# A change to a kernel

A Trainium2 kernel in raw Bass for eight cores. Each change is traced through the code before it is run; then its result is given, and at the end why.

## The inputs

From the reference program:

~~~python
kernel_name = 'mk_adaln_d1_jaxref_2048_075c8a'
~~~

The reference program's inputs, by name, type and shape, before any split over the cores:

~~~text
L0_attn_x: float32 [4, 2048, 2048]
L0_attn_wq: float32 [2048, 2048]
L0_attn_wk: float32 [2048, 2048]
L0_attn_wv: float32 [2048, 2048]
L0_attn_wo: float32 [2048, 2048]
L0_ffn_w1: float32 [8192, 2048]
L0_ffn_w2: float32 [8192, 2048]
L0_ffn_w3: float32 [2048, 8192]
L0_c: float32 [4, 2048]
L0_wmod: float32 [2048, 12288]
~~~

## The kernel

This version passes the check below. Parts that the changes do not touch are left out, as marked.

~~~python
import math
from contextlib import ExitStack
import numpy as np
import concourse.bass as bass
import concourse.mybir as mybir
from concourse.bass_utils import run_bass_kernel_spmd
F32 = mybir.dt.float32
BF16 = mybir.dt.bfloat16
AF = mybir.ActivationFunctionType
ALU = mybir.AluOpType
AX = mybir.AxisListType
B, T, D, NH, HD = 4, 2048, 2048, 16, 128
DFF = 8192
NKC = D // 128
NFC = DFF // 128
OWN = 1024
NTT = OWN // 128
SCALE_S = 1.0 / math.sqrt(HD)
MAGIC = 12582912.0
MODV = (2, 4, 3, 5)
# ... lines 21 to 28 left out
NU = NH * NTT
def unit_items(u):
    h, i = u // 8, u % 8
    if h < 12:
        g = h // 4 + 1
        p = [("K", h + 1, t) for t in range(4)] + [("Q", h + 1, t) for t in range(2)]
        p += [("V", g, 4 * (h % 4) + t) for t in range(4)]
        place = {0: (0, 1), 1: (2, "a"), 2: (3, "m0"), 3: (4, "a"),
                 4: (5, 6), 5: (7, "a"), 6: (8, "m1"), 7: (9, "a")}[i]
    elif h < 15:
        p = [("K", h + 1, t) for t in range(4)] + [("Q", h + 1, t) for t in range(2)]
        place = {0: (0, None), 1: (1, "a"), 2: (2, "m0"), 3: (None, "a"),
                 4: (3, None), 5: (4, "a"), 6: (5, "m1"), 7: (None, "a")}[i]
    else:
        p = []
        place = {0: (None, None), 1: (None, "a"), 2: ("m0", None), 3: (None, "a"),
                 4: (None, None), 5: (None, "a"), 6: ("m1", None), 7: (None, "a")}[i]
    out = []
    for w in place:
        if w is None or (w == "a" and u < 3):
            out.append(None)
        elif w == "a":
            out.append(("AV", (u - 3) // 2, 0))
        elif w == "m0" or w == "m1":
            out.append(("M", 2 * h + (w == "m1"), 0))
        else:
            out.append(p[w])
    return out
# ... lines 57 to 86 left out
ABS_AT = [range(9 * u // 4, min(256, 9 * (u + 1) // 4)) for u in range(NU)]
ON_DVE = [n % 9 in (1, 4, 7) for n in range(256)]
ABS_CNT = [sum(1 for m in range(n + 1) if ON_DVE[m] == ON_DVE[n]) for n in range(256)]
NABS_D = sum(ON_DVE)
NABS = 256 - NABS_D
def build(nc):
# ... lines 93 to 101 left out
    w1_d = nc.dram_tensor("w1", [NFC, 128, NKC * 128], F32, kind="ExternalInput").ap()
    w2_d = nc.dram_tensor("w2", [NFC, 128, NKC * 128], F32, kind="ExternalInput").ap()
# ... lines 104 to 107 left out
    row_d = nc.dram_tensor("modrow", [4, D], F32, kind="Internal").ap()
# ... lines 109 to 113 left out
    def sb(name, shape, dtype, kb):
        return nc.alloc_sbuf_tensor_at(name, shape, dtype, offset=base + int(kb * 1024)).ap()
# ... lines 116 to 124 left out
    cst = sb("cst", [128, 4], F32, 4.09375)
    st = sb("st", [128, 24], F32, 4.125)
    mv = sb("mv", [128, 4], F32, 4.25)
# ... lines 128 to 131 left out
    rws = sb("rws", [128, 4], F32, 4.40625)
    tk = sb("tk", [128, 16], F32, 4.4375)
# ... lines 134 to 138 left out
    qsb = sb("qsb", [128, 2 * OWN], BF16, 77)
# ... lines 140 to 163 left out
    ysb = sb("ysb", [128, NH * OWN], BF16, 5)
    wob = [sb("wo0", [128, NKC * 512], BF16, 113), sb("wo1", [128, NKC * 512], BF16, 81),
           sb("wo2", [128, NKC * 512], BF16, 37), sb("wo3", [128, NKC * 512], BF16, 53)]
    xres = sb("xres", [128, 2 * 2048], F32, 97)
    atmp = sb("atmp", [128, 1024], F32, 129)
    h2b = [sb("h2a", [128, 2048], F32, 181), sb("h2b", [128, 2048], F32, 69)]
    qtb = [sb("qta", [128, 2048], BF16, 77), sb("qtb", [128, 2048], BF16, 197)]
    gab = sb("gab", [128, 2048], F32, 189)
    cbb = sb("cbb", [128, 2048], F32, 165)
    sbb = sb("sbb", [128, 2048], F32, 173)
# ... lines 174 to 179 stand in the diff
    du1 = sb("du1", [128, 1024], F32, 201)
    mxb = sb("mxb", [128, 1024], BF16, 205)
    dgb = sb("dgb", [128, 1024], F32, 157)
    sbc = sb("sbc", [128, 1024], F32, 133)
    qt3 = [sb("qt3%d" % i, [128, 1024], F32, kb) for i, kb in enumerate((137, 153, 141, 181))]
    gbb = sb("gbb", [128, 2048], F32, 145)
# ... lines 186 to 190 left out
    PA = nc.alloc_psum_tensor("PA", [128, 2048], F32).ap()
    PB = nc.alloc_psum_tensor("PB", [128, 1024], F32).ap()
    PC = nc.alloc_psum_tensor("PC", [128, 1024], F32).ap()
    stack = ExitStack()
    def sem(name):
        return stack.enter_context(nc.semaphore(name))
    def sems(name, n):
        return [sem("%s%d" % (name, i)) for i in range(n)]
    ld_small, x_ld, mod_ld = sem("ld_small"), sems("x_ld", 4), sems("mod_ld", 4)
    wv_ld, wr_ld, abs_ld = sem("wv_ld"), sems("wr_ld", 5), sems("abs_ld", 4)
    wo_ld, row_st, y_st, y_ld = sems("wo_ld", 4), sem("row_st"), sems("y_st", 2), sem("y_ld")
# ... lines 202 to 214 stand in the diff
    v_bd, v_qt, v_q3, v_acc, v_out = sem("v_bd"), sem("v_qt"), sem("v_q3"), sem("v_acc"), sem("v_out")
    a_m3, a_q3 = sem("a_m3"), sem("a_q3")
    a_rope, a_silu, a_std, a_ln, a_exp = (
        sem("a_rope"), sem("a_silu"), sem("a_std"), sem("a_ln"), sem("a_exp"))
    a_abs, a_std2, a_qs, a_sq2 = sem("a_abs"), sem("a_std2"), sem("a_qs"), sem("a_sq2")
    a_rt, a_qm, a_q12, a_mg, a_su, a_sqh, a_bd = (
        sem("a_rt"), sem("a_qm"), sem("a_q12"), sem("a_mg"), sem("a_su"), sem("a_sqh"), sem("a_bd"))
    p_sq, p_init = sem("p_sq"), sem("p_init")
    pe_mod, pe_ln, pe_g, pe_s, pe_t = (
        sem("pe_mod"), sem("pe_ln"), sem("pe_g"), sem("pe_s"), sem("pe_t"))
    pe_ws, pe_wo, pe_qt, pe_du, pe_f, pe_bd = (
        sem("pe_ws"), sem("pe_wo"), sem("pe_qt"), sem("pe_du"), sem("pe_f"), sem("pe_bd"))
    pe_f2, pe_acc = sem("pe_f2"), sem("pe_acc")
    def part(t, i, n):
        return t[:, i * n:(i + 1) * n]
# ... lines 230 to 234 left out
    q123 = q12.rearrange("p (k s) -> p k s", k=NKC)
    U1 = [PA[:, 0:1024], PB[:, :]]
    U2 = [PA[:, 1024:2048], PC[:, :]]
    ACC = [part(PA, i, 512) for i in range(4)] + [part(PB, i, 512) for i in range(2)] + G
    w1f = w1_d.rearrange("a p n -> (a p n)")
    w2f = w2_d.rearrange("a p n -> (a p n)")
# ... lines 241 to 246 left out
        for it in items:
            n = INDEX[it]
            need[n % 2] = max(need[n % 2], FREED[n])
        return need
    def chunk(n):
# ... lines 252 to 258 stand in the diff
        e.dma_start(out=idf[:, :], in_=eye_d[:, :]).then_inc(ld_small, 16)
        for half in range(2):
            e.dma_start(out=rp[half][:, :], in_=pos_d[0:1, half * 1024:(half + 1) * 1024].broadcast_to(
                (64, 1024))).then_inc(ld_small, 16)
        for t in range(4):
# ... lines 264 to 277 left out
        for u in range(NU):
            for n in ABS_AT[u]:
                if n + 4 < 256:
                    e.wait_ge(v_abs if ON_DVE[n] else a_abs, ABS_CNT[n])
# ... lines 282 to 294 left out
            if u == 122:
                e.wait_ge(v_norm, 121)
                e.wait_ge(row_st, 64 * 3)
                e.dma_start(out=gab[:, :],
                            in_=row_d[0:1, :].broadcast_to((128, D))).then_inc(ga_ld, 16)
            if u in (118, 120, 124):
# ... lines 301 to 304 left out
                e.dma_start(out=ysb[:, h0 * OWN:h1 * OWN].rearrange("p (h t) -> p h t", h=h1 - h0),
                            in_=y_d[h0:h1, :, :].rearrange("h p t -> p h t")).then_inc(y_ld, 16)
        e.wait_ge(pe_g, DONE[("AV", 63, 0)])
        e.dma_start(out=part(xres, 0, 2048), in_=x_d[0:128, :]).then_inc(xr_ld[0], 16)
        e.wait_ge(a_abs, NABS)
        e.wait_ge(v_abs, NABS_D)
        e.dma_start(out=cbb[:, :], in_=row_d[1:2, :].broadcast_to((128, D))).then_inc(cs_ld, 16)
# ... lines 312 to 344 stand in the diff
        for tau in range(128):
            load_tile(tau)
        def load_x2(m):
            dgq, tt = m // 8, m % 8
            e.dma_start(out=xo[tt][:, :],
# ... lines 350 to 356 left out
        for j in range(64):
            load_tile(128 + j)
            if j == 4:
                e.wait_ge(pe_f, 256)
                e.wait_ge(row_st, 64 * 4)
                e.dma_start(out=gbb[:, :],
                            in_=row_d[3:4, :].broadcast_to((128, D))).then_inc(gb_ld, 16)
# ... lines 364 to 374 left out
        for tt in range(8):
            store_out(24 + tt)
        for tt in range(8):
            e.wait_ge(out_st[tt], 16 * 4)
    def gpsimd_program(e):
# ... lines 380 to 384 left out
        def load_piece(n):
# ... lines 386 to 388 left out
            if kind == "m":
                v, kc = MODV[i // 16] - 2, i % 16
                src = wmr_d[kc * 128:(kc + 1) * 128, v * D:(v + 1) * D]
# ... lines 392 to 404 left out
        def rotate(kind, h, t):
# ... lines 406 to 409 left out
            dst = part(ksb, h % 2, T) if kind == "K" else part(qsb, h % 2, OWN)
# ... lines 411 to 413 left out
            e.tensor_tensor(out=rt2[0:32, :], in0=src[32:64, :], in1=sinT[32:64, cs],
                            op=ALU.mult).then_inc(p_rot)
            e.tensor_tensor(out=rt2[32:64, :], in0=src[0:32, :], in1=sinT[0:32, cs],
                            op=ALU.mult).then_inc(p_rot)
            e.wait_ge(p_rot, 3 * m + 2)
            e.tensor_tensor(out=src[0:64, :], in0=src[0:64, :], in1=cosT[:, cs],
                            op=ALU.mult).then_inc(p_rot)
            e.tensor_copy(out=dst[64:128, cs], in_=src[64:128, :])
            e.wait_ge(p_rot, 3 * m + 3)
            e.tensor_tensor(out=dst[0:64, cs], in0=src[0:64, :], in1=rt2[:, :],
                            op=ALU.add).then_inc(p_kq)
# ... lines 425 to 452 left out
        e.wait_ge(a_qs, NTT)
        e.memset(sqacc[:, :], 0.0).then_inc(p_init)
        e.wait_ge(p_init, 1)
        for f in range(NFC):
# ... lines 457 to 459 left out
            e.tensor_tensor(out=sqacc[:, :], in0=sqacc[:, :], in1=ubuf[:, :],
                            op=ALU.add).then_inc(p_sq)
    def vector_program(e):
# ... lines 463 to 472 left out
        e.tensor_tensor(out=hl2[:, :, 1], in0=cvec[:, NKC:2 * NKC], in1=hl2[:, :, 0],
                        op=ALU.subtract).then_inc(v_hl)
# ... lines 475 to 479 left out
        for q in range(4):
# ... lines 481 to 486 left out
            e.tensor_scalar(out=rn[:, :], in0=ra[:, :], scalar1=R2PI, scalar2=MAGIC,
                            op0=ALU.mult, op1=ALU.add).then_inc(v_rope)
# ... lines 489 to 493 left out
            e.scalar_tensor_tensor(out=rr[:, :], in0=rn[:, :], scalar=-CW1, in1=ra[:, :],
                                   op0=ALU.mult, op1=ALU.add).then_inc(v_rope)
            for i, cw in enumerate((CW2, CW3)):
                e.wait_ge(v_rope, n + 4 + i)
                e.scalar_tensor_tensor(out=rr[:, :], in0=rn[:, :], scalar=-cw, in1=rr[:, :],
                                       op0=ALU.mult, op1=ALU.add).then_inc(v_rope)
# ... lines 500 to 504 left out
            else:
                e.tensor_scalar(out=ra[:, :], in0=rr[:, :], scalar1=-PI_F, scalar2=CW1,
                                op0=ALU.is_lt, op1=ALU.mult).then_inc(v_rope)
                e.wait_ge(v_rope, n + 7)
                e.tensor_tensor(out=rr[:, :], in0=rr[:, :], in1=ra[:, :], op=ALU.add).then_inc(v_rope)
            e.wait_ge(v_rope, n + 8)
            e.tensor_scalar(out=ra[:, :], in0=rr[:, :], scalar1=PI_F, scalar2=-CW1,
                            op0=ALU.is_gt, op1=ALU.mult).then_inc(v_rope)
            e.wait_ge(v_rope, n + 9)
            e.tensor_tensor(out=rr[:, :], in0=rr[:, :], in1=ra[:, :], op=ALU.add).then_inc(v_rope)
# ... lines 515 to 517 left out
        def ln_evict(m):
            tg, kp = m // 8, m % 8
            e.wait_ge(pe_ln, m + 1)
            for kc in (2 * kp, 2 * kp + 1):
                e.tensor_scalar(out=h_sb[:, kc * T + tg * 512:kc * T + (tg + 1) * 512],
                                in0=part(LNB[m % 6], kc % 2, 512), scalar1=modc[:, kc:kc + 1],
                                scalar2=modc[:, 16 + kc:17 + kc], op0=ALU.mult,
                                op1=ALU.add).then_inc(v_ln)
# ... lines 526 to 534 left out
        def ln_means(tg):
# ... lines 536 to 539 left out
            for q in range(4):
                e.bn_aggr(out=mv4[:, 2 * q:2 * q + 2], in_=part(st4, q, 24)).then_inc(v_ag)
        def ln_scales(tg):
# ... lines 543 to 547 left out
            e.scalar_tensor_tensor(out=ln4[:, 8:12], in0=mv4.rearrange("p (q t) -> p q t", t=2)[:, :, 0],
                                   scalar=-1.0, in1=ln4[:, 4:8], op0=ALU.mult,
                                   op1=ALU.mult).then_inc(v_rs)
            e.wait_ge(v_rs, 2 * tg + 2)
        def ln_apply(t):
# ... lines 553 to 555 left out
            e.tensor_scalar(out=xh[t % 6], in0=part(xrg, q, 2048), scalar1=ln4[:, 4 + q:5 + q],
                            scalar2=ln4[:, 8 + q:9 + q], op0=ALU.mult, op1=ALU.add).then_inc(v_xh)
# ... lines 558 to 566 left out
        e.tensor_reduce(out=modc[:, :], in_=G[0][:, 0:64].rearrange("p (n t) -> p n t", t=2),
                        axis=AX.X, op=ALU.add).then_inc(v_ca)
# ... lines 569 to 578 left out
        def add_row(i):
# ... lines 580 to 588 left out
            e.tensor_tensor(out=modacc[:, :], in0=G[n % 2], in1=modacc[:, :],
                            op=ALU.add).then_inc(g_free[n % 2])
            if i % 8 == 7:
                e.wait_ge(g_free[n % 2], FREED[n])
                if v == 0 or v == 3:
                    ng = 4 if v else 0
                    e.tensor_scalar(out=modt[:, :], in0=modacc[:, :], scalar1=0.0, scalar2=2.0,
                                    op0=ALU.is_ge, op1=ALU.mult).then_inc(v_gate)
# ... lines 597 to 599 left out
                    e.tensor_tensor(out=modacc[:, :], in0=modacc[:, :], in1=modt[:, :],
                                    op=ALU.mult).then_inc(v_gate)
# ... lines 602 to 605 left out
                    e.tensor_tensor(out=modacc[:, :], in0=modacc[:, :], in1=modt[:, :],
                                    op=ALU.mult).then_inc(v_row)
# ... lines 608 to 613 left out
        def copy_t(u):
            for hf in range(2):
                e.wait_ge(pe_t, 2 * u + hf + 1)
                e.tensor_copy(out=ptr4[:, 8 * hf:8 * hf + 8, u % 4 * 128:(u % 4 + 1) * 128],
                              in_=TB[hf].rearrange("p (k s) -> p k s", k=8)).then_inc(v_tc)
        def abs_sum(n):
            e.wait_ge(abs_ld[n % 4], 16 * (n // 4 + 1))
            e.tensor_reduce(out=accw[:, n:n + 1], in_=part(absr, n % 4, 1024), axis=AX.X,
                            op=ALU.add, apply_absolute_value=True).then_inc(v_abs)
        for u in range(NU):
            e.wait_ge(pe_s, u + 1)
            e.tensor_reduce(out=nm[:, u % 4:u % 4 + 1], in_=PA[:, :], axis=AX.X, op=ALU.max,
                            negate=True).then_inc(v_max)
            e.wait_ge(v_max, u + 1)
            e.tensor_scalar_mul(out=nm[:, 4 + u % 4:5 + u % 4], in0=nm[:, u % 4:u % 4 + 1],
# ... lines 629 to 646 stand in the diff
        e.tensor_reduce(out=wss[:, 0:2], in_=accw[:, 0:256].rearrange("p (w n) -> p w n", w=2),
                        axis=AX.X, op=ALU.add).then_inc(v_ws)
        def residual(tt, c):
            xt = part(xres, tt % 2, 2048)
            if c == 0:
                e.wait_ge(xr_ld[tt % 2], 16 * (tt // 2 + 1))
            e.wait_ge(pe_wo, 4 * tt + 2 * c + 2)
            if tt or c:
                e.wait_ge(v_x2, 2 * tt + c)
            e.tensor_tensor(out=atmp[:, :], in0=part(PA, c, 1024), in1=part(gab, c, 1024),
                            op=ALU.mult).then_inc(v_ev)
# ... lines 658 to 682 stand in the diff
            e.wait_ge(v_h2, 2 * tt + 1)
            e.scalar_tensor_tensor(out=h2, in0=h2, scalar=mv[:, 3:4], in1=sbb[:, :],
                                   op0=ALU.mult, op1=ALU.add).then_inc(v_h2)
            e.wait_ge(v_h2, 2 * tt + 2)
            if tt:
                e.wait_ge(v_tk, 6 * tt)
            e.tensor_reduce(out=tk[:, 1:2], in_=h2, axis=AX.X, op=ALU.max,
                            apply_absolute_value=True).then_inc(v_mx2)
        def token_scale(tt):
            n = 6 * tt
            if tt == 0:
                e.wait_ge(pe_ws, 1)
                e.tensor_scalar(out=wsm[:, 0:2], in0=G[0][:, 0:2], scalar1=1.0 / (DFF * D),
                                scalar2=1e-5, op0=ALU.mult, op1=ALU.max).then_inc(v_ws)
                e.wait_ge(v_ws, 2)
                e.reciprocal(out=rws[:, 0:2], in_=wsm[:, 0:2]).then_inc(v_ws)
            e.wait_ge(a_rt, tt + 1)
            e.reciprocal(out=tk[:, 3:4], in_=tk[:, 2:3]).then_inc(v_tk)
            e.wait_ge(v_mx2, tt + 1)
            e.wait_ge(v_tk, n + 1)
            e.tensor_scalar(out=tk[:, 4:5], in0=tk[:, 1:2], scalar1=tk[:, 3:4], scalar2=1e-5,
                            op0=ALU.mult, op1=ALU.max).then_inc(v_tk)
            e.wait_ge(v_tk, n + 2)
            e.reciprocal(out=tk[:, 5:6], in_=tk[:, 4:5]).then_inc(v_tk)
# ... lines 707 to 709 left out
            e.tensor_scalar(out=tk[:, 6:7], in0=tk[:, 5:6], scalar1=tk[:, 3:4], scalar2=127.0,
                            op0=ALU.mult, op1=ALU.mult).then_inc(v_tk)
            e.tensor_scalar(out=d1c[:, tt:tt + 1], in0=tk[:, 4:5], scalar1=wsm[:, 0:1],
                            scalar2=1.0 / 127.0, op0=ALU.mult, op1=ALU.mult).then_inc(v_tk)
            e.tensor_scalar(out=d2c[:, tt:tt + 1], in0=tk[:, 4:5], scalar1=wsm[:, 1:2],
                            scalar2=1.0 / 127.0, op0=ALU.mult, op1=ALU.mult).then_inc(v_tk)
# ... lines 716 to 718 left out
            e.tensor_scalar_mul(out=dg1[tt % 2][:, :], in0=idf[:, :],
                                scalar1=d1c[:, tt:tt + 1]).then_inc(v_dg)
        def put_du(tt):
            e.wait_ge(pe_du, tt + 1)
            e.tensor_copy(out=part(du1, tt, 128), in_=G[1][:, 0:128]).then_inc(v_du)
        e.wait_ge(ga_ld, 16)
# ... lines 725 to 741 stand in the diff
                e.wait_ge(pe_f2, 15 * ((tau - 131) // 16) + (tau - 131) % 16 + 1)
# ... lines 743 to 749 stand in the diff
            e.tensor_scalar_min(out=tn, in0=tn, scalar1=1.0).then_inc(v_tern)
        def gate_mult(f):
            e.wait_ge(pe_f, 4 * f + 4)
            e.wait_ge(a_su, f + 1)
            e.tensor_tensor(out=part(hff, f, OWN), in0=ubuf[:, :], in1=U2[f % 2],
                            op=ALU.mult).then_inc(v_h)
            e.wait_ge(v_h, f + 1)
            if f:
                e.wait_ge(v_mx, 2 * f)
                e.tensor_tensor(out=mxb[:, :], in0=mxb[:, :], in1=part(hff, f, OWN),
                                op=ALU.max).then_inc(v_mx)
            else:
                e.tensor_copy(out=mxb[:, :], in_=part(hff, 0, OWN)).then_inc(v_mx)
# ... lines 763 to 772 stand in the diff
                gate_mult(f - 1)
            if f == NFC - 1:
                e.wait_ge(a_abs, NABS + 128)
                e.tensor_reduce(out=wss[:, 2:3], in_=accw[:, 256:384], axis=AX.X,
                                op=ALU.add).then_inc(v_ws)
                e.wait_ge(pe_ws, 2)
                e.tensor_scalar(out=wsm[:, 2:3], in0=PA[:, 0:1], scalar1=1.0 / (DFF * D),
                                scalar2=1e-5, op0=ALU.mult, op1=ALU.max).then_inc(v_ws)
                e.wait_ge(v_ws, 5)
# ... lines 782 to 788 stand in the diff
                            op=ALU.mult).then_inc(v_u1)
            make_tern(2 * f + 3 if f < NFC - 1 else 128)
        gate_mult(NFC - 1)
        e.wait_ge(pe_bd, 1)
        e.tensor_reduce(out=mxt, in_=PA[:, 0:512].bitcast(BF16).rearrange("p (t n) -> p t n", t=8),
                        axis=AX.X, op=ALU.max, apply_absolute_value=True).then_inc(v_bd)
        e.wait_ge(v_bd, 1)
        e.tensor_tensor(out=mxt, in0=mxt, in1=d2c[:, :], op=ALU.mult).then_inc(v_bd)
# ... lines 797 to 801 left out
        e.scalar_tensor_tensor(out=s3, in0=ainv, scalar=127.0, in1=d2c[:, :], op0=ALU.mult,
                               op1=ALU.mult).then_inc(v_bd)
        e.wait_ge(v_bd, 5)
        e.tensor_tensor(out=dgb.rearrange("p (t n) -> p t n", t=8),
                        in0=idf.unsqueeze(1).broadcast_to((128, 8, 128)),
                        in1=s3.unsqueeze(2).broadcast_to((128, 8, 128)), op=ALU.mult).then_inc(v_bd)
        make_tern(129)
# ... lines 809 to 811 left out
        def quant3(k3):
            if k3 == 3:
                e.wait_ge(pe_bd, 3)
            elif k3 % 2 and k3 >= 4:
                e.wait_ge(a_q3, k3 // 2 - 1)
            e.tensor_tensor(out=qt3[k3 % 4][:, :], in0=part(hff, k3, OWN), in1=sbc[:, :],
                            op=ALU.mult).then_inc(v_qt)
            if k3 % 2 == 0:
                e.wait_ge(v_qt, k3 + 1)
                e.tensor_scalar(out=part(hff, k3, OWN), in0=qt3[k3 % 4][:, :], scalar1=MAGIC,
                                scalar2=MAGIC, op0=ALU.add, op1=ALU.subtract).then_inc(v_q3)
        def out_scale():
            e.tensor_tensor(out=dd, in0=d2c[:, :], in1=d2c[:, :], op=ALU.mult).then_inc(v_bd)
            e.wait_ge(pe_bd, 3)
            e.wait_ge(v_bd, 8)
            e.scalar_tensor_tensor(out=ms, in0=PB[:, 0:8], scalar=1.0 / DFF, in1=dd, op0=ALU.mult,
                                   op1=ALU.mult).then_inc(v_bd)
        def out_scale2():
# ... lines 830 to 832 left out
            e.tensor_tensor(out=m3, in0=mxt, in1=rs3, op=ALU.mult).then_inc(v_bd)
            e.wait_ge(v_bd, 11)
            e.tensor_scalar(out=m3, in0=m3, scalar1=1e-5, scalar2=1.0 / 127.0, op0=ALU.max,
                            op1=ALU.mult).then_inc(v_bd)
# ... lines 837 to 840 left out
        def finish(m):
# ... lines 842 to 845 left out
            e.scalar_tensor_tensor(out=part(etmp, m % 2, 512), in0=ACC[tt], scalar=m3[:, tt:tt + 1],
                                   in1=part(gbb, dgq, 512), op0=ALU.mult,
                                   op1=ALU.mult).then_inc(v_acc)
            e.wait_ge(x2_ld[tt], 16 * (dgq + 1))
            e.wait_ge(v_acc, m + 1)
            e.tensor_tensor(out=xo[tt][:, :], in0=xo[tt][:, :], in1=part(etmp, m % 2, 512),
                            op=ALU.add).then_inc(v_out)
# ... lines 853 to 865 left out
    def scalar_program(e):
# ... lines 867 to 870 left out
        for j in range(2):
            e.activation(out=tab[:, 5 + 2 * j:6 + 2 * j], in_=tab[:, j:j + 1], func=AF.Identity,
                         scale=tab[:, 4:5]).then_inc(a_rope)
        e.wait_ge(a_rope, 3)
        e.activation(out=tab[:, 6:7], in_=tab[:, 5:6], func=AF.Exp, scale=-1.0 / 64.0).then_inc(a_rope)
        e.activation(out=tab[:, 7:8], in_=tab[:, 7:8], func=AF.Exp, scale=-1.0 / 64.0).then_inc(a_rope)
        e.wait_ge(a_rope, 5)
        e.activation(out=tab[:, 7:8], in_=tab[:, 7:8], func=AF.Identity,
                     scale=tab[:, 2:3]).then_inc(a_rope)
# ... lines 880 to 884 left out
        def ln_std(tg):
# ... lines 886 to 888 left out
            e.activation(out=ln4[:, 0:4], in_=mv4.rearrange("p (q t) -> p q t", t=2)[:, :, 1],
                         func=AF.Sqrt, bias=cst[:, 0:1]).then_inc(a_std)
        def ln_evict(m):
            tg, kp = m // 8, m % 8
            e.wait_ge(pe_ln, m + 1)
            for kc in (2 * kp, 2 * kp + 1):
                e.activation(out=h_sb[:, kc * T + tg * 512:kc * T + (tg + 1) * 512],
                             in_=part(LNB[m % 6], kc % 2, 512), func=AF.Identity,
                             scale=modc[:, kc:kc + 1], bias=modc[:, 16 + kc:17 + kc]).then_inc(a_ln)
        def evict(it):
# ... lines 899 to 903 left out
            if it[0] in "KQ":
# ... lines 905 to 907 left out
                e.activation(out=raw[m % 2][:, :], in_=ps[:, :],
                             func=AF.Identity).then_inc(g_free[n % 2])
            elif it[0] == "V":
                _, g, t = it
                e.activation(out=part(part(vsb, g % 2, NKC * 512), t, 512), in_=ps[:, :],
                             func=AF.Identity).then_inc(g_free[n % 2])
            else:
# ... lines 915 to 919 left out
                else:
                    dst = part(part(ysb, 15, OWN), p - 60, 256)
                e.activation(out=dst, in_=ps[:, 0:256], func=AF.Identity).then_inc(g_free[n % 2])
# ... lines 923 to 937 left out
        def abs_sum(n, buf, ld, cnt):
            e.wait_ge(ld, cnt)
            e.activation(out=buf, in_=buf, func=AF.Abs, accum_out=accw[:, n:n + 1]).then_inc(a_abs)
        for u in range(NU):
            if u:
                evict(unit_items(u - 1)[1])
# ... lines 944 to 946 left out
            e.activation(out=part(pex, u % 2, 2048), in_=PA[:, :], func=AF.Exp,
                         bias=nm[:, 4 + u % 4:5 + u % 4], scale=SCALE_S,
                         accum_out=lsum[:, u % 4:u % 4 + 1]).then_inc(a_exp)
            evict(unit_items(u)[0])
            for n in ABS_AT[u]:
                if not ON_DVE[n]:
# ... lines 953 to 958 stand in the diff
                e.wait_ge(pe_qt, 2 * tt - 2)
            e.activation(out=qtb[tt % 2][:, :], in_=h2b[tt % 2][:, :], func=AF.Square,
                         accum_out=tk[:, 7:8]).then_inc(a_sq2)
            e.wait_ge(a_sq2, tt + 1)
            e.activation(out=tk[:, 2:3], in_=tk[:, 7:8], func=AF.Sqrt, scale=1.0 / D,
                         bias=cst[:, 1:2]).then_inc(a_rt)
        def quantise(tt):
            e.wait_ge(v_tk, 6 * tt + 4)
            e.activation(out=h2b[tt % 2][:, :], in_=h2b[tt % 2][:, :], func=AF.Identity,
                         scale=tk[:, 6:7], bias=cst[:, 2:3]).then_inc(a_qm)
            e.wait_ge(a_qm, tt + 1)
            e.activation(out=qtb[tt % 2][:, :], in_=h2b[tt % 2][:, :], func=AF.Identity,
                         bias=cst[:, 3:4]).then_inc(a_qs)
        def copy_q(tt):
            for hf in range(2):
                e.wait_ge(pe_qt, 2 * tt + hf + 1)
# ... lines 975 to 1011 stand in the diff
            if f < NFC - 1:
                round_w(2 * f + 2)
            e.wait_ge(v_u1, f + 1)
            e.activation(out=ubuf[:, :], in_=ubuf[:, :], func=AF.Silu).then_inc(a_su)
            round_w(2 * f + 3 if f < NFC - 1 else 128)
        square_h(NFC - 1)
        round_w(129)
        for j in range(62):
            if j < 16:
                for k3 in (4 * j + 1, 4 * j + 3):
                    e.wait_ge(v_qt, k3 + 1)
                    e.activation(out=qt3[k3 % 4][:, :], in_=qt3[k3 % 4][:, :], func=AF.Identity,
                                 bias=cst[:, 2:3]).then_inc(a_m3)
                    e.wait_ge(a_m3, k3 // 2 + 1)
                    e.activation(out=part(hff, k3, OWN), in_=qt3[k3 % 4][:, :], func=AF.Identity,
                                 bias=cst[:, 3:4]).then_inc(a_q3)
            if j == 1:
                e.wait_ge(v_bd, 9)
                e.activation(out=ms, in_=ms, func=AF.Sqrt, bias=cst[:, 1:2]).then_inc(a_bd)
            round_w(130 + j)
    def tensor_program(e):
        e.wait_ge(v_hl, 4)
        for m in range(8):
            e.wait_ge(mod_ld[m % 4], 16 * (m // 4 + 1))
            for nt in range(4):
                c = 4 * m + nt
                for kc in range(NKC):
                    i = e.matmul(G[0][:, 2 * c:2 * c + 2],
                                 part(mring, m % 4, NKC * 512)[:, kc * 512 + nt * 128:
                                                               kc * 512 + (nt + 1) * 128],
                                 part(hl, kc, 2), start=(kc == 0), stop=(kc == NKC - 1))
            i.then_inc(pe_mod)
        def ln_transpose(tg, kps):
            e.wait_ge(v_xh, 4 * tg + 4)
            for kp in kps:
# ... lines 1047 to 1051 left out
                for kc in (2 * kp, 2 * kp + 1):
                    for tq in range(4):
                        i = e.matmul(part(LNB[m % 6], 4 * (kc % 2) + tq, 128),
                                     part(xh[(4 * tg + tq) % 6], kc, 128), idb[:, :],
# ... lines 1056 to 1060 left out
        def project(kind, h, t):
            n = INDEX[(kind, h, t)]
            bank_wait(n)
            if kind == "V":
                if t == 0:
                    e.wait_ge(wv_ld, 64 * (h + 1))
                for kc in range(NKC):
                    i = e.matmul(G[n % 2], h_sb[:, kc * T + t * 128:kc * T + (t + 1) * 128],
                                 part(wvb, kc, 512), start=(kc == 0), stop=(kc == NKC - 1))
            else:
# ... lines 1071 to 1073 left out
                for kc in range(NKC):
                    i = e.matmul(G[n % 2], part(part(wrg, pc % 5, 2048), kc, 128),
                                 h_sb[:, kc * T + t * 512:kc * T + (t + 1) * 512],
                                 start=(kc == 0), stop=(kc == NKC - 1))
            i.then_inc(pe_g)
        def weigh_values(p):
# ... lines 1080 to 1082 left out
            if p % 16 == 0:
                for b, cnt in enumerate(freed_for([("V", h // 4, t) for t in range(16)])):
# ... lines 1085 to 1092 left out
        def mod_rows(i):
            n = INDEX[("M", i, 0)]
            bank_wait(n)
            for r in range(2):
                pc = PIECE[("m", 2 * i + r)]
                kc = (2 * i + r) % 16
                e.wait_ge(wr_ld[pc % 5], 16 * (pc // 5 + 1))
                for j in range(4):
                    ins = e.matmul(G[n % 2][32 * j:32 * j + 32, :], part(smat, kc, 32),
# ... lines 1102 to 1104 left out
        def item(it):
            if it is None:
                return
            if it[0] == "AV":
                weigh_values(it[1])
            elif it[0] == "M":
                mod_rows(it[1])
            else:
                project(*it)
        def scores(u):
# ... lines 1115 to 1119 left out
            for kb in range(4):
                ins = e.matmul(part(PA, kb, 512), part(part(qsb, h % 2, OWN), i, 128),
                               part(part(ksb, h % 2, T), kb, 512), start=True, stop=True)
            ins.then_inc(pe_s)
        def transpose_p(u):
            e.wait_ge(v_norm, u + 1)
            for hf in range(2):
                if u:
                    e.wait_ge(v_tc, 2 * u - 1 + hf)
                for j in range(8):
                    i = e.matmul(part(TB[hf], j, 128), part(part(pex, u % 2, 2048), 8 * hf + j, 128),
# ... lines 1131 to 1133 left out
        for tg in range(4):
            e.wait_ge(a_ln, 8 * tg + 8)
            e.wait_ge(v_ln, 8 * tg + 8)
            project("K", 0, tg)
            if tg < 2:
                project("Q", 0, tg)
            for t in range(4):
                project("V", 0, 4 * tg + t)
                if tg < 3 and t:
# ... lines 1143 to 1151 stand in the diff
        def transpose_q(tt):
            e.wait_ge(a_qs, tt + 1)
            for hf in range(2):
                if tt:
                    e.wait_ge(a_q12, 2 * tt - 1 + hf)
                for j in range(8):
                    i = e.matmul(part(TB[hf], j, 128), part(qtb[tt % 2], 8 * hf + j, 128),
                                 idb[:, :], is_transpose=True)
                i.then_inc(pe_qt)
# ... lines 1161 to 1165 left out
        for b, cnt in enumerate(freed_for([("AV", p, 0) for p in range(60, 64)])):
            e.wait_ge(g_free[b], cnt)
        e.wait_ge(a_exp, NU)
        for tt in range(NTT):
            for c in range(4):
                if tt == 0:
                    e.wait_ge(wo_ld[c], 64)
                else:
                    e.wait_ge(v_ev, 2 * tt - 1 + c // 2)
                for kc in range(NKC):
                    i = e.matmul(part(PA, c, 512),
                                 ysb[:, kc * OWN + tt * 128:kc * OWN + (tt + 1) * 128],
                                 part(wob[c], kc, 512), start=(kc == 0), stop=(kc == NKC - 1))
                i.then_inc(pe_wo)
                if tt == 0 and c == 1:
                    e.wait_ge(v_ws, 1)
                    e.matmul(G[0][:, 0:2], onf[:, :], wss[:, 0:2], start=True,
                             stop=True).then_inc(pe_ws)
# ... lines 1184 to 1205 stand in the diff
                    e.matmul(PA[:, 0:1], onf[:, :], wss[:, 2:3], start=True,
                             stop=True).then_inc(pe_ws)
        e.wait_ge(v_mx, 2 * NFC)
        e.wait_ge(v_ws, 5)
        for tt in range(8):
            i = e.matmul(part(PA[:, 0:512].bitcast(BF16), tt, 128), part(mxb, tt, 128), idb[:, :],
# ... lines 1212 to 1218 left out
        for tt in range(8):
# ... lines 1220 to 1222 left out
        for j in range(64):
            dgq, g = j // 16, j % 16
            e.wait_ge(v_tern, 128 + j + 1)
# ... lines 1226 to 1228 left out
            tn = part(tern, (128 + j) % 3, 2048)
            for tt in range(8):
                if g == 0 and dgq:
                    e.wait_ge(v_acc, 8 * (dgq - 1) + tt + 1)
                for k in range(4):
                    k3 = 4 * g + k
                    i = e.matmul(ACC[tt], hff[:, k3 * OWN + tt * 128:k3 * OWN + (tt + 1) * 128],
                                 part(tn, k, 512), start=(k3 == 0), stop=(k3 == NFC - 1))
# ... lines 1237 to 1247 left out
def _host_prep(inputs, b, half):
    x = np.asarray(inputs["L0_attn_x"][b])
    own = half * OWN
# ... lines 1251 to 1262 left out
def _host_weights(inputs):
    w3 = np.asarray(inputs["L0_ffn_w3"])
    wmod = np.asarray(inputs["L0_wmod"])
    sa_ca = wmod[:, 0:2 * D].reshape(NKC, 128, 8, 512).transpose(2, 1, 0, 3)
    return {
        "wq": _til(inputs["L0_attn_wq"], D, D),
        "wk": _til(inputs["L0_attn_wk"], D, D),
# ... lines 1270 to 1285 left out
    for core in range(8):
# ... lines 1287 to 1292 left out
    for core in range(8):
# ... lines 1294 to 1297 left out
~~~

## The check

Each version is built for the chip and then run in the instruction-level simulator with its race detector on. The run must end, and the outputs must be finite and agree with the reference within bounds. A version can fail by a data race, a semaphore race, a deadlock, NaN or inf, wrong values, a read of memory that it has not written, or a refusal by the build. The simulator fills memory that was never written with NaN and refuses most reads of bytes that still belong to an earlier tile.

## Change 1, to the kernel above

~~~diff
--- before.py
+++ after.py
@@ -174,6 +174,7 @@
     hff = sb("hff", [128, NFC * OWN], BF16, 5)
     q12 = sb("q12", [128, NKC * OWN], BF16, 133)
     wld = sb("wld", [128, 4 * 1024], F32, 165)
+    wld0 = sb("wld0", [128, 4 * 1024], F32, 113)
     sqacc = sb("sqacc", [128, 1024], F32, 181)
     tern = sb("tern", [128, 3 * 2048], BF16, 185)
     ubuf = sb("ubuf", [128, 1024], F32, 197)
@@ -202,13 +203,15 @@
     ga_ld, cs_ld, gb_ld = sem("ga_ld"), sem("cs_ld"), sem("gb_ld")
     xr_ld, x2_st = sems("xr_ld", 2), sems("x2_st", 2)
     w_ld, x2_ld, out_st = sems("w_ld", 4), sems("x2_ld", 8), sems("out_st", 8)
+    w0_ld = sems("w0_ld", 2)
     v_const, v_rope, v_hl, v_ca = sem("v_const"), sem("v_rope"), sem("v_hl"), sem("v_ca")
     v_bn, v_ag, v_rs, v_xh, v_ln = sem("v_bn"), sem("v_ag"), sem("v_rs"), sem("v_xh"), sem("v_ln")
     g_free = sems("g_free", 2)
     p_rot, p_kq, v_abs = sem("p_rot"), sem("p_kq"), sem("v_abs")
     v_max, v_bias, v_gate = sem("v_max"), sem("v_bias"), sem("v_gate")
     v_rec, v_norm, v_tc, v_row = sem("v_rec"), sem("v_norm"), sem("v_tc"), sem("v_row")
-    v_ws, v_ev, v_x2, v_bn2, v_ag2 = sem("v_ws"), sem("v_ev"), sem("v_x2"), sem("v_bn2"), sem("v_ag2")
+    v_ws, v_ev, v_x2 = sem("v_ws"), sem("v_ev"), sem("v_x2")
+    a_st2, a_mean = sem("a_st2"), sem("a_mean")
     v_rs2, v_h2, v_mx2, v_tk = sem("v_rs2"), sem("v_h2"), sem("v_mx2"), sem("v_tk")
     v_dg, v_du = sem("v_dg"), sem("v_du")
     v_t, v_tern, v_u1, v_h, v_mx = sem("v_t"), sem("v_tern"), sem("v_u1"), sem("v_h"), sem("v_mx")
@@ -252,7 +255,14 @@
         return flat[n // 128][(n % 128) * 131072:(n % 128 + 1) * 131072].rearrange(
             "(p n) -> p n", p=128)
     def ring_of(tau, hf):
-        return 3 * tau + hf if tau < 128 else 384 + 2 * (tau - 128) + hf
+        if tau >= 128:
+            return 380 + 2 * (tau - 128) + hf
+        return 3 * tau + hf - 4 if tau >= 2 else tau
+    def weights(tau, hf):
+        return part(wld0, 2 * tau + hf, 1024) if tau < 2 else part(wld, ring_of(tau, hf) % 4, 1024)
+    RING = [(tau, 2) for tau in range(2)]
+    RING += [(tau, hf) for tau in range(2, 128) for hf in range(3)]
+    RING += [(tau, hf) for tau in range(128, 192) for hf in range(2)]
     def sync_program(e):
         e.dma_start(out=cvec[:, 0:NKC], in_=cvec_d[:, :]).then_inc(ld_small, 16)
         e.dma_start(out=tab[:, 0:3], in_=fr_d[:, :]).then_inc(ld_small, 16)
@@ -312,33 +322,37 @@
         e.dma_start(out=sbb[:, :], in_=row_d[2:3, :].broadcast_to((128, D))).then_inc(cs_ld, 16)
         e.dma_start(out=part(xres, 1, 2048), in_=x_d[128:256, :]).then_inc(xr_ld[1], 16)
         for tt in range(NTT):
+            if tt == NTT - 1:
+                e.wait_ge(pe_wo, 4 * tt + 1)
+                for tau in range(2):
+                    for hf in range(2):
+                        e.dma_start(out=weights(tau, hf), in_=part((w1_d, w2_d)[tau][0], hf,
+                                                                   1024)).then_inc(w0_ld[tau], 16)
             e.wait_ge(v_x2, 2 * tt + 2)
             e.dma_start(out=x2_d[tt * 128:(tt + 1) * 128, :],
                         in_=part(xres, tt % 2, 2048)).then_inc(x2_st[tt % 2], 16)
             if tt + 2 < NTT:
                 e.wait_ge(x2_st[tt % 2], 16 * (tt // 2 + 1))
-                e.wait_ge(v_h2, 2 * tt + 1)
+                e.wait_ge(v_h2, 2 * tt + 2)
                 e.dma_start(out=part(xres, tt % 2, 2048),
                             in_=x_d[(tt + 2) * 128:(tt + 3) * 128, :]).then_inc(xr_ld[tt % 2], 16)
         def slot_free(n):
             m = n - 4
             if m < 0:
                 e.wait_ge(v_h2, 2 * NTT)
-            elif m < 384 and m % 3 == 2:
-                e.wait_ge(a_abs, NABS + m // 3 + 1)
-            elif m < 384:
-                e.wait_ge(v_t, 2 * (m // 3) + m % 3 + 1)
+            elif RING[m][1] == 2:
+                e.wait_ge(a_abs, NABS + RING[m][0] + 1)
             else:
-                e.wait_ge(v_t, 256 + m - 384 + 1)
+                e.wait_ge(v_t, 2 * RING[m][0] + RING[m][1] + 1)
         def load_tile(tau):
             src = (w1_d, w2_d)[tau % 2][tau // 2] if tau < 128 else w3_d[tau - 128]
-            for hf in range(2):
+            for hf in range(2 if tau >= 2 else 0):
                 n = ring_of(tau, hf)
                 slot_free(n)
                 e.dma_start(out=part(wld, n % 4, 1024),
                             in_=part(src, hf, 1024)).then_inc(w_ld[n % 4], 16)
             if tau < 128:
-                n = 3 * tau + 2
+                n = ring_of(tau, 2)
                 slot_free(n)
                 e.dma_start(out=part(wld, n % 4, 1024),
                             in_=chunk(256 + tau)).then_inc(w_ld[n % 4], 16)
@@ -629,18 +643,18 @@
                                 scalar1=SCALE_S).then_inc(v_bias)
             if u:
                 unit_evict(unit_items(u - 1)[1])
-            if u:
-                copy_t(u - 1)
+            for n in ABS_AT[u]:
+                if ON_DVE[n]:
+                    abs_sum(n)
             e.wait_ge(a_exp, u + 1)
             e.reciprocal(out=lsum[:, 4 + u % 4:5 + u % 4],
                          in_=lsum[:, u % 4:u % 4 + 1]).then_inc(v_rec)
             e.wait_ge(v_rec, u + 1)
             e.tensor_scalar_mul(out=part(pex, u % 2, 2048), in0=part(pex, u % 2, 2048),
                                 scalar1=lsum[:, 4 + u % 4:5 + u % 4]).then_inc(v_norm)
+            if u:
+                copy_t(u - 1)
             unit_evict(unit_items(u)[0])
-            for n in ABS_AT[u]:
-                if ON_DVE[n]:
-                    abs_sum(n)
         copy_t(NU - 1)
         e.wait_ge(a_abs, NABS)
         e.wait_ge(v_abs, NABS_D)
@@ -658,25 +672,15 @@
             e.wait_ge(v_ev, 2 * tt + c + 1)
             e.tensor_tensor(out=part(xt, c, 1024), in0=part(xt, c, 1024), in1=atmp[:, :],
                             op=ALU.add).then_inc(v_x2)
-        def stats2(tt):
-            xt = part(xres, tt % 2, 2048)
-            e.wait_ge(v_x2, 2 * tt + 2)
-            if tt:
-                e.wait_ge(v_h2, 2 * tt)
-            for c in range(4):
-                i = e.bn_stats(out=st[:, c * 6:(c + 1) * 6], in_=part(xt, c, 512))
-            i.then_inc(v_bn2)
-            e.wait_ge(v_bn2, tt + 1)
-            e.bn_aggr(out=mv[:, 0:2], in_=st[:, :]).then_inc(v_ag2)
         def modulate(tt):
             h2 = h2b[tt % 2][:, :]
             if tt == 0:
                 e.wait_ge(cs_ld, 32)
             if tt >= 2:
                 e.wait_ge(a_qs, tt - 1)
-            e.wait_ge(v_ag2, tt + 1)
+            e.wait_ge(a_mean, tt + 1)
             e.scalar_tensor_tensor(out=h2, in0=part(xres, tt % 2, 2048), scalar=mv[:, 0:1],
-                                   in1=cbb[:, :], op0=ALU.subtract, op1=ALU.mult).then_inc(v_h2)
+                                   in1=cbb[:, :], op0=ALU.add, op1=ALU.mult).then_inc(v_h2)
             e.wait_ge(a_std2, tt + 1)
             e.reciprocal(out=mv[:, 3:4], in_=mv[:, 2:3]).then_inc(v_rs2)
             e.wait_ge(v_rs2, tt + 1)
@@ -725,17 +729,16 @@
         for tt in range(NTT + 1):
             if tt < NTT:
                 residual(tt, 0)
+                residual(tt, 1)
             if tt:
                 token_scale(tt - 1)
-            if tt < NTT:
-                residual(tt, 1)
-                stats2(tt)
-                modulate(tt)
             if tt >= 2:
                 put_du(tt - 2)
+            if tt < NTT:
+                modulate(tt)
         def make_tern(tau):
             if 3 <= tau < 131:
-                e.wait_ge(pe_f, 2 * (tau - 3) + 2)
+                e.wait_ge(pe_f, 2 * (tau - 3) + (2 if tau > 3 else 3))
             elif tau >= 131 and tau % 16 == 2:
                 e.wait_ge(pe_acc, 8 * ((tau - 131) // 16 + 1))
             elif tau >= 131:
@@ -743,7 +746,7 @@
             tn = part(tern, tau % 3, 2048)
             for hf in range(2):
                 e.wait_ge(a_mg, 2 * tau + hf + 1)
-                e.tensor_scalar(out=part(tn, hf, 1024), in0=part(wld, ring_of(tau, hf) % 4, 1024),
+                e.tensor_scalar(out=part(tn, hf, 1024), in0=weights(tau, hf),
                                 scalar1=MAGIC, scalar2=-1.0, op0=ALU.subtract,
                                 op1=ALU.max).then_inc(v_t)
             e.wait_ge(v_t, 2 * tau + 2)
@@ -763,10 +766,10 @@
             e.wait_ge(v_mx, 2 * f + 1)
             e.scalar_tensor_tensor(out=mxb[:, :], in0=part(hff, f, OWN), scalar=-1.0,
                                    in1=mxb[:, :], op0=ALU.mult, op1=ALU.max).then_inc(v_mx)
-        e.wait_ge(a_qs, NTT)
+        e.wait_ge(a_qs, NTT - 1)
         make_tern(0)
+        make_tern(1)
         put_du(NTT - 1)
-        make_tern(1)
         e.wait_ge(v_du, NTT)
         for f in range(NFC):
             if f:
@@ -782,7 +785,7 @@
                 e.reciprocal(out=rws[:, 2:3], in_=wsm[:, 2:3]).then_inc(v_ws)
             if f < NFC - 1:
                 make_tern(2 * f + 2)
-            e.wait_ge(pe_f, 4 * f + 2)
+            e.wait_ge(pe_f, 4 * f + 2 if f else 3)
             if f:
                 e.wait_ge(p_sq, f)
             e.tensor_tensor(out=ubuf[:, :], in0=U1[f % 2], in1=du1[:, :],
@@ -953,6 +956,26 @@
                     abs_sum(n, part(absr, n % 4, 1024), abs_ld[n % 4], 16 * (n // 4 + 1))
         evict(unit_items(NU - 1)[1])
         evict(("AV", 63, 0))
+        def stats2(tt):
+            xt = part(xres, tt % 2, 2048)
+            e.wait_ge(v_x2, 2 * tt + 2)
+            if tt >= 2:
+                e.wait_ge(pe_qt, 2 * tt - 2)
+            if tt:
+                e.wait_ge(a_std2, tt)
+            e.activation(out=qtb[tt % 2][:, :], in_=xt, func=AF.Identity,
+                         accum_out=tk[:, 8:9]).then_inc(a_st2)
+            if tt:
+                e.wait_ge(v_h2, 2 * tt)
+            e.wait_ge(a_st2, 2 * tt + 1)
+            e.activation(out=mv[:, 0:1], in_=tk[:, 8:9], func=AF.Identity,
+                         scale=-1.0 / D).then_inc(a_mean)
+            e.wait_ge(a_mean, tt + 1)
+            e.activation(out=qtb[tt % 2][:, :], in_=xt, func=AF.Square, bias=mv[:, 0:1],
+                         accum_out=mv[:, 1:2]).then_inc(a_st2)
+            e.wait_ge(a_st2, 2 * tt + 2)
+            e.activation(out=mv[:, 2:3], in_=mv[:, 1:2], func=AF.Sqrt, scale=1.0 / D,
+                         bias=cst[:, 0:1]).then_inc(a_std2)
         def square2(tt):
             e.wait_ge(v_h2, 2 * tt + 2)
             if tt >= 2:
@@ -975,37 +998,43 @@
                 e.activation(out=q123[:, 8 * hf:8 * hf + 8, tt * 128:(tt + 1) * 128],
                              in_=TB[hf].rearrange("p (k s) -> p k s", k=8),
                              func=AF.Identity).then_inc(a_q12)
-        for tt in range(NTT + 1):
-            if tt:
-                quantise(tt - 1)
-            if tt >= 2:
-                copy_q(tt - 2)
-            if tt < NTT:
-                e.wait_ge(v_ag2, tt + 1)
-                e.activation(out=mv[:, 2:3], in_=mv[:, 1:2], func=AF.Sqrt,
-                             bias=cst[:, 0:1]).then_inc(a_std2)
-                square2(tt)
-        copy_q(NTT - 1)
         def round_w(tau):
             col = tau % 2 if tau < 128 else 2
             if tau == 0:
                 e.wait_ge(v_ws, 3)
             elif tau == 128:
                 e.wait_ge(v_ws, 6)
+            if tau < 2:
+                e.wait_ge(w0_ld[tau], 32)
             for hf in range(2):
                 n = ring_of(tau, hf)
-                e.wait_ge(w_ld[n % 4], 16 * (n // 4 + 1))
-                e.activation(out=part(wld, n % 4, 1024), in_=part(wld, n % 4, 1024),
-                             func=AF.Identity, scale=rws[:, col:col + 1],
-                             bias=cst[:, 2:3]).then_inc(a_mg)
-            if tau < 128:
-                n = 3 * tau + 2
-                abs_sum(256 + tau, part(wld, n % 4, 1024), w_ld[n % 4], 16 * (n // 4 + 1))
+                if tau >= 2:
+                    e.wait_ge(w_ld[n % 4], 16 * (n // 4 + 1))
+                e.activation(out=weights(tau, hf), in_=weights(tau, hf), func=AF.Identity,
+                             scale=rws[:, col:col + 1], bias=cst[:, 2:3]).then_inc(a_mg)
+            if 2 <= tau < 128:
+                sum_w3(tau)
+        def sum_w3(tau):
+            n = ring_of(tau, 2)
+            abs_sum(256 + tau, part(wld, n % 4, 1024), w_ld[n % 4], 16 * (n // 4 + 1))
         def square_h(f):
             e.wait_ge(v_h, f + 1)
             e.activation(out=ubuf[:, :], in_=part(hff, f, OWN), func=AF.Square).then_inc(a_sqh)
-        round_w(0)
-        round_w(1)
+        for tt in range(NTT + 1):
+            if tt == NTT - 1:
+                round_w(0)
+                round_w(1)
+            if tt < NTT:
+                stats2(tt)
+            if tt:
+                quantise(tt - 1)
+            if tt >= 2:
+                copy_q(tt - 2)
+            if tt < NTT:
+                square2(tt)
+        copy_q(NTT - 1)
+        sum_w3(0)
+        sum_w3(1)
         for f in range(NFC):
             if f:
                 square_h(f - 1)
@@ -1143,9 +1172,9 @@
                     ln_transpose(tg + 1, ((0, 1), (2, 3), (4, 5, 6, 7))[t - 1])
         for u in range(NU):
             scores(u)
+            item(unit_items(u)[0])
             if u:
                 transpose_p(u - 1)
-            item(unit_items(u)[0])
             item(unit_items(u)[1])
         transpose_p(NU - 1)
         weigh_values(63)
@@ -1184,22 +1213,28 @@
                 if tt >= 2 and c == 3:
                     transpose_q(tt - 2)
         transpose_q(NTT - 2)
+        def product(f, w, us, th):
+            tn = part(tern, (2 * f + w) % 3, 2048)
+            for kc in range(NKC):
+                i = e.matmul(part(us[f % 2], th, 512), part(tn, kc, 128),
+                             q12[:, kc * OWN + th * 512:kc * OWN + (th + 1) * 512],
+                             start=(kc == 0), stop=(kc == NKC - 1))
+            i.then_inc(pe_f)
+        e.wait_ge(a_q12, 8)
+        e.wait_ge(v_ev, 16)
+        for w, us in enumerate((U1, U2)):
+            e.wait_ge(v_tern, w + 1)
+            product(0, w, us, 0)
         transpose_q(NTT - 1)
         e.wait_ge(a_q12, 16)
-        e.wait_ge(v_ev, 16)
         e.wait_ge(v_du, NTT)
         for f in range(NFC):
             for w, us in enumerate((U1, U2)):
                 e.wait_ge(v_tern, 2 * f + w + 1)
                 if f >= 2:
                     e.wait_ge((v_u1, v_h)[w], f - 1)
-                tn = part(tern, (2 * f + w) % 3, 2048)
-                for th in range(2):
-                    for kc in range(NKC):
-                        i = e.matmul(part(us[f % 2], th, 512), part(tn, kc, 128),
-                                     q12[:, kc * OWN + th * 512:kc * OWN + (th + 1) * 512],
-                                     start=(kc == 0), stop=(kc == NKC - 1))
-                    i.then_inc(pe_f)
+                for th in range(0 if f else 1, 2):
+                    product(f, w, us, th)
                 if f == NFC - 1 and w == 0:
                     e.wait_ge(v_h, NFC - 1)
                     e.wait_ge(v_ws, 4)
~~~

### Trace

1. Hunks in order.
   - `wld0` added at 113 KiB, 16 KiB; `w0_ld` (2), `a_st2` and `a_mean` added, `v_bn2` and `v_ag2` dropped.
   - `ring_of`, `weights`, `RING` and `slot_free` renumber the `wld` slots.
   - Sync: early loads into `wld0` at tt=7; the `xres` reload waits `v_h2` 2tt+2.
   - DVE attention: `abs_sum` moves ahead of `a_exp`, `copy_t(u-1)` moves after the normalise.
   - DVE: `stats2` goes to ACT, `modulate` adds, the tt loop is reordered, `make_tern`/`pe_f` counts and the `a_qs` wait change.
   - ACT: new `stats2`, reordered loop with early `round_w(0)`, `round_w(1)`, then `sum_w3`.
   - PE: `item(...[0])` precedes `transpose_p`; two `product` calls precede `transpose_q(7)`.

2. Who else holds the bytes of `wld0`? It spans 113 to 129. `wo0` spans the same bytes, `xres` ends at 113 and `atmp` starts at 129. The last reader of `wo0` is c=0 of tt=7, which makes `pe_wo` 4*7+1=29. Sync waits 29 before the DMAs. Later `hff` parts 54 to 62 cover these bytes; DVE reads them in `make_tern(0/1)` and waits `v_t` 2 and 4, and ACT's in-place writes precede through `a_mg`. Ordered.

3. Are the right bytes loaded and awaited? tau=0 takes `w1_d[0]`, tau=1 takes `w2_d[0]`, two halves each, 32 on `w0_ld[tau]`. `round_w` waits 32, the full total, so no partial completion can satisfy it. `rws` columns 0 and 1 come with `v_ws` 3 in `token_scale(0)`.

4. Ring numbers. `ring_of(0,2)`=0, (1,2)=1, (2,0)=2, (2,2)=4, (127,2)=379, (128,0)=380. `RING` has 2+378=380 entries before tau=128, so the index agrees. Load n=4 has m=0, `RING`=(0,2), and waits `a_abs` NABS+1, given by `sum_w3(0)`. n=6 has m=2, (2,0), and waits `v_t` 5, the first half of tern 2. For tau=128, hf=0 the count is 257, equal to 2*128+0+1. Loads 0 to 3 wait `v_h2` 16, the last read of `sbb`; `cbb` was read one step earlier. ACT's order 0, 1, 2... keeps the `a_abs` counts true.

5. ACT `stats2` and its scratch. `qtb[tt%2]` is overwritten: for tt>=2 it waits `pe_qt` 2tt-2, both halves of `transpose_q(tt-2)`. For tt=0 `qtb[0]` covers `qsb`; every score matmul was already awaited through `v_x2`. What else lay at 197 before tt=1 is left out. `tk[:,8:9]` is reused after `a_std2` tt, which follows `a_mean` tt. `mv[:,0:1]` and `mv[:,2:3]` wait `v_h2` 2tt, after both DVE reads. `mv[:,1:2]` waits `a_std2` tt. Each same-engine read (`tk` 8, `mv` 0, `mv` 1) has a wait on its producer.

6. Values: `mv[:,0]` = -sum/D, so `op0=ALU.add` subtracts the mean. Sum of (x-mean)^2, scaled by 1/D, plus `cst[:,0]`, under the root matches the old variance. The output cast of the scratch does not feed the result.

7. Can the `xres` reload beat ACT's second read? `v_h2` 2tt+2 follows `v_rs2`, which follows `a_std2` tt+1, which follows the Square. It cannot.

8. Cycle in the tt loops? Middle trip tt=4: DVE residuals need `pe_wo` 20; PE needs `v_ev` 7 and 8 from tt=3. ACT `stats2(4)` needs `pe_qt` 6, from `transpose_q(2)`, needing `a_qs` 3 from ACT trip 3. `put_du(2)` needs the matmul for `pe_du` 3, whose line is left out; at the latest it stands with `transpose_q(2)`. `modulate(4)` needs `a_mean` 5 and `a_qs` 3. `quantise(3)` needs `v_tk` 22 from `token_scale(3)`, issued before `modulate(4)`. None runs forward in trips, and those within trip 4 close no cycle.

9. Last trips. ACT at tt=7 blocks in `round_w(0)` until `pe_wo` 29; PE needs `v_ev` 13, and `transpose_q(4)` with `a_qs` 5, both from earlier trips. Then `stats2(7)` needs `pe_qt` 12, from `transpose_q(5)` with `a_qs` 6 and `a_q12` 9 and 10, all from ACT trip 6. `copy_q(5)` comes in trip 7 and serves `transpose_q(6)`. DVE at tt=8 finishes `token_scale(7)` on `a_rt` 8 and `put_du(6)`, then makes terns 0 and 1, then `put_du(7)`. PE runs its two products on `v_tern` 1 and 2, then `transpose_q(7)`. Putting `make_tern(1)` ahead of `put_du(7)` is what keeps this free of a cycle.

10. Early terns' bytes. Tern 0 is at 185 to 189, inside `h2a` (181 to 189). The last user is tt=6: `quantise(6)` completes as `a_qs` 7, exactly the new wait. Tile 7 uses 69 to 77. Tern 1 covers the first half of `gab`; residual(7,1) waits `v_ev` 16 before its add. `ubuf` covers `qtb[1]`, still read by `transpose_q(7)`, but DVE writes it after `pe_f` 3, issued later on PE. The Trainium skill states that matmuls start and complete in program order.

11. Early products. They write PA columns 0:512 and 1024:1536, guarded by `v_ev` 16. They read columns 0:512 of each `q12` chunk, tiles 0 to 3, guarded by `a_q12` 8; `copy_q(4..7)` writes columns 512 up. f=1 enters PB and PC after `a_q12` 16 and `v_du` 8. The definitions of `TB` and `G` are left out; PA lay with the residual matmuls while both were in use, so neither is in PA.

12. `pe_f` order is now w0/th0, w1/th0, w0/th1, w1/th1. `make_tern(3)` waits 3, when w0 is complete; tau=4 waits 4; the f=0 `U1` read waits 3, banks 0 and 1 finished, while PE writes bank 3. `gate_mult(0)` waits 4. From f=1 on, 4f+2 holds as before.

13. Attention order, u=50. DVE `abs_sum` takes n=112 to 114; load n needs sum n-4, at most 110, belonging to unit 49 or earlier. ACT does its share there without DVE trip 50. u=0 uses n=0 and 1, in the first four loads, whose lines are left out. PE's item 0 needs the bank of two items earlier, evicted by the end of trip u-1 or at its next start. `transpose_p(u-1)` needs `v_norm` u and `v_tc` 2u-3+hf, from DVE trip u-1. `copy_t(u-1)` then needs only that transpose.

14. Does `copy_t` overwrite a `ptr4` slot in use? Unit u-1 reuses the slot of u-5, consumed by an AV item in PE trip u-2 or u-3, before the `pe_t` awaited. The AV item is second in its unit, so moving item 0 does not pass it over a transpose it needs.

15. Net semaphores grow by two. New activation operands are [128,1] SBUF scalars and SBUF tensors, legal for ScalarE.

16. No fault was met. The riskiest access is tern 0 written over `h2a`, closed by `e.wait_ge(a_qs, NTT - 1)`; next is the load over `wo0`, closed by `e.wait_ge(pe_wo, 4 * tt + 1)`. The remaining doubt sits in left-out sync lines and buffer placements. The forecast is a pass.

Verdict before the run: it passes the check (chance of passing: 87 in 100).

### Result

The version passed the check. It also gave the right result on a Trainium2 chip.

## Why change 1 passed

A near version failed with a data race:

~~~text
PsumBankConflict: PSUM bank conflict (core 0): DVE READ(PA) and the earlier PE WRITE(PA) both use PSUM bank 1, partitions 0-31, and nothing orders them: the earlier instruction is PE instruction #7865 and engine DVE is only synchronized with PE instructions through #7849.
Prior Instruction I-20160 :  PE Matmult out=[dt.float32@PA_set+512:[[2048, 128], [1, 512]]] in=[dt.bfloat16@q12_108_set+15872:[[16384, 128], [1, 512]], dt.bfloat16@tern_112_set+1920:[[6144, 128], [1, 128]]] start_tensor_calc=False stop_tensor_calc=True tile_size=(128, 128) tile_position=(0, 0)  update:S[pe_f]++1
[cut]
~~~

From that version to this one:

~~~diff
--- before.py
+++ after.py
@@ -739,5 +739,5 @@
         def make_tern(tau):
             if 3 <= tau < 131:
-                e.wait_ge(pe_f, 2 * (tau - 3) + 2)
+                e.wait_ge(pe_f, 2 * (tau - 3) + (2 if tau > 3 else 3))
             elif tau >= 131 and tau % 16 == 2:
                 e.wait_ge(pe_acc, 8 * ((tau - 131) // 16 + 1))
@@ -786,5 +786,5 @@
             if f < NFC - 1:
                 make_tern(2 * f + 2)
-            e.wait_ge(pe_f, 4 * f + 2)
+            e.wait_ge(pe_f, 4 * f + 2 if f else 3)
             if f:
                 e.wait_ge(p_sq, f)
~~~

It could break most easily where f=0's products are split. PE now runs `product(0, w, us, 0)` for both weights before either second half, so `pe_f` counts w0/th0, w1/th0, w0/th1, w1/th1. A count of 2 no longer means that `U1[0]`, which is `PA[:, 0:1024]`, is complete.

`e.wait_ge(pe_f, 4 * f + 2 if f else 3)` holds the DVE read until w0/th1 has finished. PE may then be writing w1/th1 at PA columns 1536:2048, which is bank 3.

The near version waited for 2. Its message names that pair: a DVE read of PA against PE #7865, which writes PA+512, bank 1. The operands `q12`+15872 (15*1024+512) and `tern`+1920 (15*128) make it the last matmul of w0/th1. DVE was ordered only through #7849, 16 instructions earlier, so that group was not covered.

The other differing line, in `make_tern`, keeps tern 3 off tern 0's slot until count 3. DVE reaches it after the corrected read's wait, so beside that wait it is redundant.

The rule is the message's, and the Trainium skill's PSUM page agrees: two engines on one bank and quadrant need ordering. The increment order comes from the code.

The trace in hindsight. The forecast was right. Step 12 decided it: it derives the new `pe_f` order and closes the read with count 3, the very spot of the near version's race; step 16 nevertheless ranks two other accesses as riskiest.
Step 2, "`hff` parts 54 to 62": 16 KiB from 113 is parts 54 to 61.
Step 13, "DVE `abs_sum` takes n=112 to 114": `range(112, 114)` is 112 and 113, and only 112 is on DVE; its conclusion stands.
Step 5 left the earlier use of 197 open. Steps 8 and 9 rest on the unprinted `pe_du` matmul, step 11 on the unprinted `TB` and `G`, step 14 on unprinted `weigh_values` lines. The pass settles these doubts for the simulator's check, and the chip gave the right result.

To carry over. When matmul groups that share one counting semaphore are issued in a new order, relist which group each count stands for, then recheck every wait on it, both for the PSUM reads and for reuse of the operand's buffer.
